# A change to a kernel

A Trainium2 kernel in Tile. Each change is traced through the code before it is run; then its result is given, and at the end why.

## The inputs

From the reference program:

~~~python
kernel_name = 'mk_perceiver_d1_seqx_r2_819b60'
~~~

The reference program's inputs, by name, type and shape:

~~~text
x: float32 [4, 128, 2048]
pos_BxS: int32 [4, 128]
ctx_1024: float32 [4, 2048, 512]
L0_xattn_attn_read_w: float32 [512, 3, 4]
L0_xattn_attn_read_g: float32 [1536]
L0_xattn_attn_read_b: float32 [1536]
L0_xattn_qkv_w: float32 [3, 512, 512]
L0_xattn_attn_wod_w: float32 [520, 512]
L0_xattn_attn_wab_w: float32 [112, 512]
L0_xattn_attn_wab_b: float32 [112]
L0_xattn_attn_du_w: float32 [512, 8]
L0_xattn_attn_du_b: float32 [512]
L0_xattn_mlp_read_w: float32 [512, 2, 4]
L0_xattn_mlp_read_g: float32 [1024]
L0_xattn_mlp_read_b: float32 [1024]
L0_xattn_mlp_wod_w: float32 [520, 2048]
L0_xattn_mlp_wab_w: float32 [112, 2048]
L0_xattn_mlp_wab_b: float32 [112]
L0_xattn_mlp_du_w: float32 [512, 8]
L0_xattn_mlp_du_b: float32 [512]
L0_attn_scales_q: float32 [16, 4096]
L0_attn_scales_k: float32 [16, 1024]
L0_attn_scales_v: float32 [16, 1024]
L0_attn_scales_o: float32 [32, 2048]
L0_attn_qw_q: int32 [2048, 4096]
L0_attn_qw_k: int32 [2048, 1024]
L0_attn_qw_v: int32 [2048, 1024]
L0_attn_qw_o: int32 [4096, 2048]
L0_ffn_base_w: float32 [2048, 2048]
L0_ffn_base_b: float32 [2048]
L0_ffn_A: float32 [64, 2048]
L0_ffn_B: float32 [16, 2048, 64]
L0_ffn_router_w: float32 [16, 2048]
~~~

## The kernel

This version passes the check below. Parts that the changes do not touch are left out, as marked.

~~~python
import collections
import functools
import heapq
import itertools
import math
import operator
from contextlib import ExitStack, contextmanager
import numpy as np
import concourse.bass as bass
import concourse.tile as tile
from concourse import mybir
from concourse.masks import make_causal_mask, make_identity
# ... lines 13 to 19 left out
P = 128
B, S = 4, 128
T = B * S
# ... lines 23 to 36 left out
OUT_LATE = 0.3
EAGER_LAST = 1.0
OUT_AT, OUT_SPAN = 4.3, 1.5
CHAIN, CHAIN_MAX = 0.1, 1.0
ORD2 = "pvsg"
BWQ = 6
SPANS = ((0.35, 0.8), (0.05, 0.75))
BU = 6
BA = 2
NSC = 5
LAST = 0
LN3 = (0, 0.25, 0.5, 0.7)
LD = 0.4
BEFORE = 2
NW3 = 4
NS3 = 8
AHEAD_3 = 5
FIRST_W, FIRST_AT = 1, 2.0
BX, BW, BS2, BSL = 12, 8, 11, 5
ORD1 = ("tensor", "vector", "scalar", "gpsimd")
TV = ()
MIX_P = (1, 3)
SWITCH = 0.2
TILES = 3.0
TAB_A = (True, False)
# ... lines 62 to 67 stand in the diff
    "base13": -477, "base14": 9, "base15": -96, "base16": 1, "base19": -5, "base2": -665, "base20": -64,
    "base22": 17, "base23": -26, "base24": -125, "base25": 45, "base26": 70, "base27": -436, "base28": 53,
    "base30": -225, "base31": -44, "base32": -3, "base34": 73, "base35": -163, "base4": 30, "base5": -455,
    "base6": 382, "base7": 131, "base8": 18, "base9": 30, "bn0": 447, "bn1": -286, "bn2": -65, "bn3": 123,
    "bn3_0": 37, "bn3_1": -40, "bn3_10": -546, "bn3_11": 17, "bn3_12": 5, "bn3_13": 18, "bn3_14": 6,
    "bn3_15": 10, "bn3_16": -26, "bn3_17": 65, "bn3_18": -473, "bn3_2": 80, "bn3_20": -38, "bn3_21": -229,
    "bn3_22": 31, "bn3_24": -14, "bn3_25": -9, "bn3_26": -60, "bn3_27": 33, "bn3_28": -94, "bn3_29": -26,
    "bn3_3": -327, "bn3_30": 3, "bn3_31": -12, "bn3_4": -1, "bn3_5": 49, "bn3_6": -443, "bn3_7": 137,
    "bn3_8": -470, "bn3_9": -194, "bn4": 1846, "bn5": -481, "bn6": -11, "conv0": 30, "conv1": 92, "conv2": 235,
    "conv3": 211, "conv4": -236, "conv5": -1301, "decay0": 55, "decay1": 51, "decay10": -1040, "decay11": -715,
    "decay12": -156, "decay13": 4, "decay14": -185, "decay15": 25, "decay2": -16, "decay3": -625, "decay4": 121,
    "decay5": 16, "decay6": -159, "decay7": -43, "decay8": -688, "decay9": -52, "diag0": -206, "diag1": -5,
    "diag10": -419, "diag11": -209, "diag2": -69, "diag3": -146, "diag5": 40, "diag6": -71, "diag7": -123,
    "diag9": 2, "divide0": 18, "divide1": 16, "divide10": 76, "divide12": 8, "divide13": 177, "divide14": 122,
    "divide15": 11, "divide2": -1, "divide3": -91, "divide5": 125, "divide6": -29, "divide7": 66, "divide8": 19,
    "divide9": 25, "early0": -42, "early1": -62, "early10": 193, "early11": 88, "early12": 194, "early13": 143,
    "early14": -21, "early15": 253, "early16": -145, "early17": 37, "early18": 131, "early19": 124,
    "early2": 34, "early20": 104, "early21": 120, "early22": 34, "early23": 37, "early24": -3, "early25": -13,
    "early26": -452, "early3": -135, "early4": -75, "early5": -154, "early6": -52, "early7": 4, "early8": 42,
    "early9": 95, "enter0": -499, "enter10": -271, "enter11": -260, "enter12": 69, "enter13": 55, "enter14": 71,
    "enter15": -7, "enter16": -120, "enter17": -176, "enter18": -355, "enter19": -4, "enter2": -468,
    "enter20": -184, "enter21": 188, "enter22": 31, "enter23": -180, "enter24": -1267, "enter25": -399,
    "enter26": 25, "enter27": -2, "enter28": -31, "enter29": -103, "enter3": -510, "enter30": -92,
    "enter31": 112, "enter3_0": 78, "enter3_1": 131, "enter3_2": 8, "enter3_3": -543, "enter3_4": 1213,
# ... lines 92 to 176 left out
    "bn3_": 10, "conv": 20, "decay": -5, "decay12": -3, "divide": 110, "enter10": -160, "gated19": -3,
    "gated31": 10, "mix": 75, "mix10": -3, "mix14": -3, "mix15": -80, "mix3": -10, "mix5": -10, "mix6": -20,
    "out_m1": 10, "parts": -160, "parts10": 80, "product10": -3, "product5": -160, "rope2": -40,
    "rows": 160, "scores0": 160, "scores1": 40, "scores2": 40, "select": -5, "select3": 80, "split": -10,
    "spread": -15, "spread20": -40, "spread8": 20, "stat": 120, "stat2": -40, "turn1_": 20, "turn1_10": 40,
    "turn1_3": -10, "turn2_4": 320, "turn3_14": -160, "turn4_0": -10, "turn4_2": 160, "turn4_6": -3,
    "turn5": 20, "values4": -320, "vend": -40, "z2": 320,
}
ZD = (2,)
E, RK = 16, 64
TWO_PI_1 = 6.28125
TWO_PI_2 = float(np.float32(0.0019340515136718750))
TWO_PI_3 = float(np.float32(2 * math.pi - TWO_PI_1 - 0.0019340515136718750))
MAGIC = 12582912.0
PI_IN = float(np.nextafter(np.float32(math.pi), np.float32(0)))
MASKED = -1e30
ROOT_1, ROOT_2 = 32.0 ** -0.25, 128.0 ** -0.25
class Plan:
    TIME = {
        "dma": (0.4, 3.6), "swap": (0.7, 3.6), "block": (0.457, 0.43), "evict_v": (0.662, 0.85),
        "evict_s": (0.575, 0.77), "add": (1.26, 1.38), "reduce": (0.6, 0.72), "exp": (0.575, 0.62), "exps": (2.3, 2.5), "divides": (1.2, 1.36),
        "root": (0.2, 0.26), "divide": (0.3, 0.46), "scores": (1.12, 1.3), "turn": (0.46, 0.6),
        "values": (0.89, 1.1), "half": (0.233, 0.43), "less_v": (0.39, 0.58), "less_s": (0.34, 0.53), "lessadd": (0.70, 0.84), "copy": (0.5, 0.65), "low": (0.61, 0.75),
        "copy_w": (0.85, 1.0), "low_w": (1.0, 1.2),
        **{"conv%d" % n: (0.1 + 0.107 * n, 0.26 + 0.107 * n) for n in range(1, 7)},
    }
    class Op:
        __slots__ = ("engine", "time", "emit", "rank", "needs", "takes", "gives", "out", "at", "end", "chain", "twins", "add")
    def __init__(self, room):
        self.room, self.ops, self.last_block, self.adds = dict(room), [], None, 0
    def op(self, engine, kind, emit, rank, needs=(), takes=None, gives=(), chain=None):
        o = Plan.Op()
        time = self.TIME.get(kind) or self.TIME[kind + "_" + engine]
        o.engine, o.time, o.emit, o.rank, o.takes, o.gives = engine, time, emit, rank, takes, list(gives)
        o.needs, o.out, o.at, o.end, o.chain, o.twins, o.add = len(set(map(id, needs))), [], 0.0, math.inf, chain, (), None
        for n in {id(n): n for n in needs}.values():
            n.out.append(o)
        if kind in ("block", "half"):
            self.last_block = len(self.ops)
        self.ops.append(o)
        return o
    def either(self, sum_, scale, add):
        add.out = sum_.out
        sum_.twins, scale.twins, add.twins = (scale, add), (sum_,), (sum_,)
        scale.add = add
        return sum_
    def run(self):
        free = dict.fromkeys("pvsgS", 0.0)
        room, order, ready = self.room, {id(o): i for i, o in enumerate(self.ops)}, {e: [] for e in free}
        events, now, n = [], 0.0, 0
        for o in self.ops:
            if not o.needs:
                ready[o.engine].append(o)
        while n < len(self.ops):
            moved = False
            for e, todo in ready.items():
                if free[e] > now + 1e-9:
                    continue
                best = None
                for o in todo:
                    if o.add and (free["v"] - now + 0.66 * sum(bool(x.twins) for x in ready["v"]) + 0.19 + TURN
                                  < max(0.77, free["g"] - now + 1.26 * (self.adds - 0.5)) + 1.38):
                        continue
                    if o.at <= now + 1e-9 and (o.takes is None or room[o.takes] > 0):
                        late = min(max(o.chain.end - now - o.time[1], 0.0), CHAIN_MAX) if o.chain else 0.0
                        cost = o.rank + CHAIN * late, order[id(o)]
                        if best is None or cost < least:
                            best, least = o, cost
                if best is None:
                    continue
                todo.remove(best)
                best.emit()
                moved, n = True, n + 1
                if best.add or e == "v":
                    for o in best.twins:
                        n, o.needs = n + 1, -1
                        if o in ready[o.engine]:
                            ready[o.engine].remove(o)
                if best.add:
                    self.adds += 1
                elif e == "g" and best.twins:
                    self.adds -= 1
                    best.twins[0].end = now + best.time[1]
                if best.takes:
                    room[best.takes] -= 1
                free[e], best.end = now + best.time[0], now + best.time[1]
                heapq.heappush(events, (free[e], n, None))
                heapq.heappush(events, (now + best.time[1], n, best))
            if moved:
                continue
            assert events, "nothing can start"
            now, _, done = heapq.heappop(events)
            if done is None:
                continue
            for tag in done.gives:
                room[tag] += 1
            for o in done.out:
                if o.needs < 0:
                    continue
                o.needs -= 1
                o.at = max(o.at, now)
                if o.needs == 0:
                    ready[o.engine].append(o)
class Recorded(Exception):
    pass
class Deferred:
    ENGINES = ("tensor", "vector", "scalar", "gpsimd", "sync")
    class Call:
        __slots__ = (
            "engine", "name", "args", "kwargs", "rank", "index", "needs", "out", "soon", "at", "end", "uses", "cost",
            "lock", "part", "group", "part_of",
        )
    class Engine:
        def __init__(self, owner, name):
            self.owner, self.name = owner, name
        def __getattr__(self, what):
            real = getattr(getattr(self.owner.nc, self.name), what)
            if not self.owner.on or what == "engine":
                return real
            return lambda *a, **k: self.owner.add(self.name, what, a, k)
    def __init__(self, tc, plan):
        self.tc, self.nc, self.on, self.plan = tc, tc.nc, False, plan
        self.calls, self.part, self.history, self.tiles, self.names = [], 0, {}, [], {}
        self.group, self.shift = None, 0
        self.phase, self.table, self.entered, self.masks = [], None, None, {}
        for e in self.ENGINES:
            setattr(self, e, Deferred.Engine(self, e))
    @contextmanager
    def step(self, group, by):
        before, self.group, self.shift = (self.group, self.shift), group, by
        yield
        self.group, self.shift = before
# ... lines 309 to 315 stand in the diff
    def where(self, ap):
        dims = list(ap.ap)
        step = dims[0][0]
        p0, f0 = divmod(ap.offset, step)
        key = (f0, tuple(map(tuple, dims[1:])))
        m = self.masks.get(key)
        if m is None:
            m = 1
            for stride, count in reversed(dims[1:]):
                if stride == 1 and m == 1:
                    m = (1 << count) - 1
                elif stride:
                    m = functools.reduce(operator.or_, (m << stride * j for j in range(count)))
            m <<= f0
            self.masks[key] = m
        return p0, p0 + dims[0][1], m
    def add(self, engine, name, args, kwargs):
        c = Deferred.Call()
        c.engine, c.name, c.args, c.kwargs, c.index, c.part = engine, name, args, kwargs, len(self.calls), self.part
        self.calls.append(c)
        c.group = self.group
        if self.plan:
            return
        c.rank, c.out, c.soon, c.at, c.end, c.uses = c.index * 1.000001 - self.shift, [], [], 0.0, None, []
        aps = [(k, a) for k, a in list(enumerate(args)) + list(kwargs.items()) if isinstance(a, bass.AP)]
        writes = [a for k, a in aps if k in (0, "out", "accum_out")]
        reads = [a for k, a in aps if k not in (0, "out", "accum_out")]
        if name == "matmul" and not kwargs.get("start", True):
            reads.append(writes[0])
        needs = {}
        for write, ap in [(False, a) for a in reads] + [(True, a) for a in writes]:
            if ap.space == bass.MemoryType.DRAM:
                continue
            p0, p1, m = self.where(ap) if ap.space == bass.MemoryType.SB else (0, P, 1)
            past = self.history.setdefault(ap.tensor.name, [])
            for o, w, q0, q1, n in past:
                if (write or w) and o is not c and q0 < p1 and p0 < q1 and m & n:
                    needs[id(o)] = o
            if write:
                past[:] = [h for h in past if not (p0 <= h[2] and h[3] <= p1 and h[4] | m == m)]
            past.append((c, write, p0, p1, m))
            t = self.names.get(ap.tensor.name)
            if t is not None:
                if t not in c.uses:
                    c.uses.append(t)
                    self.tiles[t][2] += 1
        if engine == "scalar":
            kind = self.table_of(name, args)
            if kind and kind != self.table:
                for o in self.phase:
                    needs[id(o)] = o
                self.phase, self.table, self.entered = [], kind, c
            if kind:
                if self.entered is not c:
                    needs[id(self.entered)] = self.entered
                self.phase.append(c)
        c.needs = list(needs.values())
# ... lines 373 to 380 left out
    def price(self, c, reads, writes):
# ... lines 382 to 385 left out
        psum = any(a.space == bass.MemoryType.PSUM for a in reads + writes)
        big = [a for a in reads if size(a) >= 16]
        few = sum(1 for a in reads if size(a) == 1 and wide > 1)
        if c.engine == "tensor":
# ... lines 390 to 392 left out
            elif reads[0].dtype == F32R:
# ... lines 394 to 396 left out
            c.part_of = reads[0].shape[0] < P or writes[0].shape[0] < P
# ... lines 398 to 400 left out
        if c.engine == "sync":
            kb = size(writes[0]) * (writes[0].shape[0] if writes[0].space != bass.MemoryType.DRAM else 128) * 4e-3
            return (0.33 + max(0.0, kb / 300.0 - 0.33), kb / 300.0 + 2.0), False
        if c.engine == "gpsimd":
# ... lines 405 to 411 left out
        if c.engine == "scalar":
# ... lines 413 to 430 left out
    def issue(self, order):
        self.on, self.part = False, self.part + 1
        if not self.plan:
            return
        kinds = {getattr(self.nc, e).engine for e in order}
        calls, self.calls = self.calls, self.calls[:0]
        base = self.plan[2][self.part - 1]
        with self.tc.manual_schedule(engines=kinds) if kinds else ExitStack():
            for i in self.plan[0][self.part - 1]:
                c = calls[i - base]
                getattr(getattr(self.nc, c.engine), c.name)(*c.args, **c.kwargs)
    def solve(self):
# ... lines 443 to 446 left out
        place, queue, room = [0] * len(self.tiles), {}, {}
        tag_of, users, held = [t[0] for t in self.tiles], [t[2] for t in self.tiles], set()
        for tag, bufs, _ in self.tiles:
            room.setdefault(tag, collections.deque(range(bufs)))
        for c in sorted(calls, key=lambda c: c.rank):
            for n in c.uses:
                if n not in held:
                    held.add(n)
                    queue.setdefault(tag_of[n], collections.deque()).append(n)
        held.clear()
        for c in calls:
            for o in c.needs:
                (o.soon if o.engine == c.engine == "tensor" else o.out).append(c)
            c.needs = len(c.needs)
            if not c.needs:
                todo[c.engine].append(c)
        free = dict.fromkeys(self.ENGINES, 0.0)
        now, done, events, port, wants, tick, part = 0.0, 0, [], 0.0, None, itertools.count(1), 0
        same, part_of = None, False
        while done < len(calls):
            moved = False
            for e, ready in todo.items():
                if free[e] > now + 1e-9:
                    continue
                best, last = None, same if e == "tensor" else ()
                for c in ready:
                    rank = c.rank - (1e6 if c.group == last else 0)
                    if c.at > now + 1e-9 or c.part > part or best is not None and rank >= least:
                        continue
                    if all(n in held or room[tag_of[n]] and queue[tag_of[n]][0] == n for n in c.uses):
                        best, least = c, rank
                if best is None:
                    continue
                if best.lock:
                    if port > now + 1e-9:
                        wants = e
                        heapq.heappush(events, (port, -next(tick), None))
                        continue
                    if wants not in (None, e):
                        wants = None
                        heapq.heappush(events, (now + 1e-3, -next(tick), None))
                        continue
                    wants, port = None, now + best.cost[0]
                ready.remove(best)
                order[part].append(best.index)
                done, moved, left[part] = done + 1, True, left[part] - 1
                if not left[part]:
                    part += 1
                for n in best.uses:
                    if n not in held:
                        held.add(n)
                        place[n] = room[tag_of[n]].popleft()
                        queue[tag_of[n]].popleft()
                turn = 0.0
                if e == "tensor":
                    turn = SWITCH if best.part_of != part_of else 0.0
                    same, part_of = best.group, best.part_of
                free[e], best.end = now + best.cost[0] + turn, now + best.cost[1] + turn
                heapq.heappush(events, (free[e], 2 * next(tick), best))
                heapq.heappush(events, (best.end, 2 * next(tick) + 1, best))
# ... lines 507 to 512 left out
            for n in c.uses if k % 2 else ():
                users[n] -= 1
                if not users[n]:
                    room[tag_of[n]].append(place[n])
            for o in c.out if k % 2 else c.soon:
                o.needs -= 1
                o.at = max(o.at, now)
                if not o.needs:
                    todo[o.engine].append(o)
        raise Recorded((order, place, base), now)
class Ring:
    def __init__(self, nc, pool, bufs):
        self.nc, self.pool, self.bufs = nc, pool, bufs
    def tile(self, shape, dtype, tag, name, bufs=None):
        return self.nc.tile(self.pool, shape, dtype, tag, name, bufs or self.bufs)
@with_exitstack
def tile_kernel(ctx: ExitStack, tc: tile.TileContext, io: dict, plan):
    nc = Deferred(tc, plan)
    PSUM = bass.MemoryType.PSUM
    const = ctx.enter_context(tc.tile_pool(name="const", bufs=1))
    big = ctx.enter_context(tc.tile_pool(name="big", bufs=1))
    def over(ap, n):
        return ap.unsqueeze(1).to_broadcast([ap.shape[0], n, ap.shape[1]])
    def heads(ap):
        return ap.rearrange("p (h k) -> p h k", k=P)
    def param(name, shape):
        t = const.tile(shape, F32, tag=name, name=name)
# ... lines 540 to 542 left out
    def ahead(step):
# ... lines 544 to 546 left out
        by = AHEAD_BY.get(f"{step}{n}", AHEAD_BY.get(step, 0))
        return tc.high_priority(by) if by else ExitStack()
    def in_order(names):
        kinds = {"p": nc.tensor, "v": nc.vector, "s": nc.scalar, "g": nc.gpsimd}
        return tc.manual_schedule(engines={kinds[n].engine for n in names}) if names else ExitStack()
    TMPS = {"acc": 3, "kT": 2, "qT": 3, "v": 2, "soft": 2, "softT": 2, "swap": 2, "scaled": NSC}
# ... lines 553 to 572 left out
    R = big.tile([P, KT, T], F32, tag="R", name="R")
# ... lines 574 to 584 left out
    def rstd(pool, var):
        r = pool.tile(list(var.shape), F32, tag="rstd", name="rstd", bufs=6)
        nc.gpsimd.tensor_scalar(r, var, 1e-5, None, ALU.add)
        nc.gpsimd.tensor_tensor(r, r, minus_half[:, : r.shape[1]], ALU.pow)
# ... lines 589 to 593 left out
    class Norm:
# ... lines 595 to 597 left out
        def enter(self, b):
            stats = self.tiny.tile([P, HT, 6], F32, tag="stats", name="stats")
            tok = []
            for t in range(HT):
                with ahead("bn3_"):
# ... lines 603 to 608 left out
                    tok.append(tp)
            with ahead("root3_"):
                mv = self.tiny.tile([P, 2], F32, tag="mv", name="mv")
                nc.vector.bn_aggr(mv, stats.rearrange("p t s -> p (t s)"))
                rs = rstd(self.tiny, mv[:, 1:2])
                nm = self.tiny.tile([P, 1], F32, tag="nmr", name="nmr")
                nc.vector.scalar_tensor_tensor(nm, mv[:, 0:1], -1.0, rs, ALU.mult, ALU.mult)
            with ahead("enter3_"):
                self.z[b] = z = [self.tile() for _ in range(HT)]
                for t in range(HT):
                    if self.grouped:
                        dst = z[t].rearrange("p (i c k) -> p c i k", c=C, k=32)
                        src = tok[t].rearrange("p (c i k) -> p c i k", c=C, k=32)
                    else:
                        dst, src = z[t], tok[t]
                    if t in ZD:
                        nc.vector.tensor_scalar(dst, src, rs, nm, ALU.mult, ALU.add)
                    else:
                        nc.scalar.activation(dst, src, AF.Identity, scale=rs, bias=nm)
        def leave(self, b):
            z = self.z.pop(b)
            bs = slice(b * S, (b + 1) * S)
            for q in range(HT):
                with ahead("turn4_"):
                    tp = self.ps_out()
                    for i in range(4):
                        src = z[q][:, i * P : (i + 1) * P] if self.grouped else z[i][:, q * P : (q + 1) * P]
# ... lines 636 to 642 stand in the diff
        nc.on = True
        hold = Ring(nc, one.enter_context(tc.tile_pool(name="hold", bufs=1)), 1)
        par = one.enter_context(tc.tile_pool(name="par", bufs=1))
        ring = Ring(nc, one.enter_context(tc.tile_pool(name="ring", bufs=1)), 1)
        keep = Ring(nc, one.enter_context(tc.tile_pool(name="keep", bufs=1)), 1)
        tiny = Ring(nc, one.enter_context(tc.tile_pool(name="tiny", bufs=1)), 6)
        early = ExitStack()
        pre = Ring(nc, early.enter_context(tc.tile_pool(name="pre", bufs=1, side="right")), 1)
        temp = [pre, BS2]
        HS = T // 2
        TB = 64
        ALL = slice(None)
        def half(hf):
            return slice(hf * HS, (hf + 1) * HS)
        def slots(pool, tag, bufs, shape, dt=F32):
            return pool.tile(list(shape), dt, tag=tag, name=tag, bufs=bufs)
        def shared(shape, dt=F32):
            return slots(keep, "Y", 8, shape, dt)
        def wt(shape=(P, T), dt=F32):
            return slots(temp[0], "s2", temp[1], shape, dt)
        def short(shape, dt=F32):
            return slots(pre, "X", BX, shape, dt)
        def heavy(shape):
            return slots(ring, "W", BW, shape, F32R)
        def param1(name, shape, pool=par):
            t = pool.tile(shape, F32, tag=name, name=name)
# ... lines 669 to 672 left out
        def at(pair, *index):
# ... lines 674 to 678 left out
        def parts(w, shape, tile_of, on):
            hi, lo = (tile_of([P, 2 * T])[:, : w.shape[1]] for _ in range(2))
# ... lines 681 to 683 left out
            return tuple(a.rearrange("p (a b) -> p a b", b=shape[-1]) for a in (hi, lo))
        def weight(src, shape, tile_of, on):
            return parts(fetch(src, math.prod(shape)), shape, tile_of, on)
# ... lines 687 to 735 left out
        class Read:
# ... lines 737 to 767 left out
            def stat(self):
                mv = tiny.tile([P, 2, 2], F32, tag="mv2", name="mv2")
                tok = []
                with ahead("stat"):
                    for b in range(2):
# ... lines 773 to 782 left out
                        tok.append(tp)
# ... lines 784 to 815 left out
        def diagonals(name, n_out, o):
            out = []
            for t2 in range(2):
# ... lines 819 to 826 left out
                out.append(d)
# ... lines 828 to 849 left out
        def spread_1(r):
# ... lines 851 to 855 left out
            for f in range(2):
# ... lines 857 to 865 left out
                out.append(t)
# ... lines 867 to 887 left out
        class Project:
            def __init__(self, hf, o, read):
                self.hf, self.o, self.read = hf, o, read
            def product(self):
# ... lines 892 to 894 left out
                for j2 in range(2):
                    with ahead("product"):
                        pq = ps_p()
                        for k in range(HT):
                            w = w_qkv[o][k // 2]
                            if o == 2:
                                three(
                                    pq, at(y, ALL, k, slice(j2 * S, (j2 + 1) * S)), at(w, ALL, k % 2),
# ... lines 903 to 907 left out
                        for i in range(2):
                            j = 2 * j2 + i
                            for k in range(HT):
                                w = w_qkv[o][k // 2]
                                three(
                                    pq[:, half(i)], at(w, ALL, k % 2, slice(j * P, (j + 1) * P)),
                                    at(y, ALL, k), k == 0, k == HT - 1,
# ... lines 915 to 917 left out
                    self.raw.append(raw)
# ... lines 919 to 984 left out
        class Write:
# ... lines 986 to 1013 left out
            def select(self):
                rows = [(self.sp, 0), (self.sp, 1), (self.sp, 2), (self.ab, 3)], [(self.rec, c) for c in range(3)]
                self.tables = []
                for n, srcs in enumerate(rows):
                    with ahead("select"):
                        banks = []
                        for i in range(0, len(srcs), 2):
# ... lines 1021 to 1025 left out
                            banks.append(pa.rearrange("p (a s) -> p a s", s=HS)[:, : min(2, len(srcs) - i)])
                        if self.tab:
                            t = self.tab([P, len(srcs), HS])
                            for i, pa in enumerate(banks):
                                nc.scalar.copy(t[:, 2 * i : 2 * i + pa.shape[1]], pa)
                            banks = [t]
                    self.tables.append(banks)
            def decays(self, t):
                delta = self.delta[t // 2][:, t % 2, :]
                r3 = r4[:, 0:3, t, half(self.hf)]
                with ahead("decay"):
# ... lines 1037 to 1043 left out
                    for i, table in enumerate(self.tables[1]):
                        x = e[:, n * i : n * i + table.shape[1]]
# ... lines 1046 to 1079 left out
        if True:
# ... lines 1081 to 1084 left out
            for b in range(B):
                next(norm)
# ... lines 1087 to 1126 left out
        def product_a(hf, out, w):
            for k in range(HT):
                three(out, w(k), at(att[hf].out, ALL, k), k == 0, k == HT - 1)
        def out_a(hf, t2):
            with ahead("out_a"):
                po = ps_p()
                for i in range(2):
                    cols = slice((2 * t2 + i) * P, (2 * t2 + i + 1) * P)
                    product_a(hf, po[:, half(i)], lambda k: at(wod_a[k // 2], ALL, k % 2, cols))
# ... lines 1136 to 1140 left out
        def rows_a(hf):
            pc = ps_p()
            with ahead("rows_a"):
                product_a(hf, pc[:, :HS], lambda k: at(wcat_a, ALL, k))
# ... lines 1145 to 1182 left out
        acc = ps1.tile([P, T], F32, tag="acc", name="acc")
# ... lines 1184 to 1186 left out
        def gate_in(hf, p):
# ... lines 1188 to 1190 left out
            for o in range(2):
                with ahead("gated"):
                    pg.append(ps_p())
                    for i in range(2):
                        for k in range(HT):
                            three(
                                pg[o][:, half(i)], at(w2[o], ALL, k, slice(i * P, (i + 1) * P)),
                                at(ys[hf, o].out, ALL, k), k == 0, k == HT - 1,
# ... lines 1199 to 1208 left out
        def M(hf, p):
# ... lines 1210 to 1213 left out
            return at(N, ALL, slice(2 * p, 2 * p + 2), half(hf))
        m0 = {}
        def low(hf, p):
            with ahead("low"):
                w = weight(io["w_cat_m"][p], (2, P), lambda shape: slots(late, "wcat", 2, [P, 2 * P], F32R), nc.vector)
                for i in range(2):
                    m = 2 * p + i
                    three(acc[:, half(hf)], at(w, ALL, i), at(M(hf, p), ALL, i), m == 0, m == MT - 1)
        def add_x(src, r):
            with ahead("add_x"):
                xf = slots(hold, "st", 3, [P, r.shape[1], HS])
# ... lines 1225 to 1234 left out
        early.close()
        nc.on = True
        norm = ctx.enter_context(tc.tile_pool(name="norm", bufs=1, side="right"))
        N.extend(norm.tile([P, KT, T], F32R, tag=tag, name=tag) for tag in ("Nh", "Nl"))
        late = Ring(nc, one.enter_context(tc.tile_pool(name="late", bufs=1)), 1)
        fa = ctx.enter_context(tc.tile_pool(name="fa", bufs=1, side="right"))
        first_sum = fa.tile([P, EARLY, T], F32, tag="w3", name="first_sum")
        temp[:] = [late, BSL]
        def out_m(hf, t2):
            po = ps_p()
            for i in range(2):
                t = 2 * t2 + i
                for j in range(2):
                    with ahead("load_od"):
                        w = weight(io["w_od_m"][t][:, j * 2 * T : (j + 1) * 2 * T], (8, P), heavy, nc.vector)
                    with ahead("out_m"):
                        for k in range(8):
                            m = 8 * j + k
                            three(po[:, half(i)], at(w, ALL, k), at(M(hf, m // 2), ALL, m % 2), m == 0, m == MT - 1)
# ... lines 1254 to 1262 left out
        def chain(hf):
            w = writes[hf]
            w.rows(acc[:, half(hf)])
# ... lines 1266 to 1283 left out
        chain(0)
# ... lines 1285 to 1317 left out
                    else:
                        part = both if i + j == 0 else wt()
                        for k in range(2):
                            nc.scalar.activation(part[:, half(k)], pm[:, half(k)], AF.Copy, scale=scales[k])
                        if i + j:
                            nc.gpsimd.tensor_tensor(both, both, part, ALU.add)
            if j:
                with ahead("early"):
                    nc.gpsimd.tensor_tensor(both[:, half(0)], both[:, half(0)], both[:, half(1)], ALU.add)
        start = [lambda u=u, j=j: begin(u, j) for u in range(EARLY) for j in range(2)]
        chain(1)
        for t2 in range(2):
            o = out_m(1, t2)
            for i in range(2):
                writes[1].write(2 * t2 + i, o[i])
            start.pop(0)()
        for b in (2, 3):
            norm_2.enter(b)
            start.pop(0)()
        for b in (2, 3):
            norm_2.leave(b)
            start.pop(0)()
        nc.issue(ORD1)
        return cos2, sin2, base_b, s_h, fa, first_sum
    with ExitStack() as one:
# ... lines 1343 to 1352 stand in the diff
        gw, gq, ga = (two.enter_context(tc.tile_pool(name=n, bufs=1)) for n in ("gw", "gq", "ga"))
# ... lines 1354 to 1362 stand in the diff
        ))
        op = plan.op
        ev = {}
        class Stream:
            def __init__(self, src, order, rank, step):
                self.src, self.ready, self.w, self.left = src, {}, {}, {}
                n = (len(order) + 5) // 6
                for c in range(n):
                    a, b = len(order) * c // n, len(order) * (c + 1) // n
                    self.chunk(order[a:b], rank + a * step - LEAD)
            def chunk(self, blocks, rank):
                lo, n = min(blocks), len(blocks)
                box = {}
                def load():
                    box["wi"] = gw.tile([P, 6 * P], I32, tag="wi", name="wi", bufs=4)
                    nc.sync.dma_start(out=box["wi"][:, : n * P], in_=self.src[:, lo * P : (lo + n) * P])
                def convert():
                    w = gq.tile([P, 6 * P], F32R, tag="wq", name="wq", bufs=BWQ)
                    nc.scalar.activation(w[:, : n * P], box["wi"][:, : n * P], AF.Copy, bias=-8.0)
                    for i in range(n):
                        self.w[lo + i] = w[:, i * P : (i + 1) * P]
                got = op("S", "dma", load, rank - DMA_LEAD, takes="wi")
                done = op("s", "conv%d" % n, convert, rank, [got], takes="wq", gives=["wi"])
                left = [n]
                for i in blocks:
                    self.ready[i] = done
                    self.left[i] = left
            def block(self, i, rank, hi_lo, after, how, kind, cols=ALL):
# ... lines 1391 to 1393 left out
                def mul():
                    hi, lo = hi_lo()
                    box["pm"] = pm = ps_u()[:, cols]
                    nc.tensor.matmul(pm, self.w[i], hi, start=True, stop=False)
                    nc.tensor.matmul(pm, self.w[i], lo, start=False, stop=True)
                m = op("p", "block" if cols == ALL else "half", mul, rank, [self.ready[i], *after], takes="u", gives=[] if left[0] else ["wq"], chain=kind[0] if kind else None)
                return how(box, m, rank, kind)
        def take_d(acc, s, part=""):
            def how(box, m, rank, before):
                return op(
                    "v", "less" if part else "evict", lambda: nc.vector.scalar_tensor_tensor(acc(), box["pm"], s, acc(), ALU.mult, ALU.add),
                    rank, [m, *before], gives=["u"],
                )
            return how
        def take_p(acc, s, part=""):
            def how(box, m, rank, before):
                def scale():
                    box["t"] = t = tmp("scaled")[:, : acc().shape[1]]
                    nc.scalar.activation(t, box["pm"], AF.Copy, scale=s)
                sc = op("s", "less" if part else "evict", scale, rank, [m], takes="scaled", gives=["u"])
                return op(
                    "g", part + "add", lambda: nc.gpsimd.tensor_tensor(acc(), acc(), box["t"], ALU.add),
                    rank, [sc, *before], gives=["scaled"],
                )
            return how
        def take(acc, s):
            def how(box, m, rank, before):
                ways = [w(acc, s)(box, m, rank, before) for w in (take_d, take_p)]
                return plan.either(ways[0], plan.ops[-2], ways[1])
            return how
        def take_first(acc, s, part=""):
            def how(box, m, rank, before):
                return op(
                    "s", "less" if part else "evict", lambda: nc.scalar.activation(acc(), box["pm"], AF.Copy, scale=s),
                    rank, [m], takes=None if part else "acc", gives=["u"],
# ... lines 1429 to 1432 left out
        def project(u):
# ... lines 1434 to 1436 left out
            for g in range(KT):
                rank = u + (
# ... lines 1439 to 1442 left out
                def acc(u=u):
                    if u not in accs:
                        accs[u] = first_sum[:, u, :] if begun else tmp("acc")
                    return accs[u][:, cols]
                how = (take_first if g == 0 else take_p if g < NP and u else take_d)(acc, s, part)
                last = st.block(
                    g, rank, lambda g=g: (Nh[:, g, cols], Nl[:, g, cols]), [], how, [last] if last else [], cols
                )
            return last
        def turn_key(u, last, tag, put):
# ... lines 1453 to 1467 left out
            rank = u + 2 - 1
            d = op("S", "swap", swap, rank, [last], takes="swap")
            c = op("g", "add", cos, rank, [last, d], takes=tag, gives=["acc"] if u >= EARLY else [])
            n = op("g", "add", sin, rank, [d, c])
            return op("g", "add", add, rank, [c, n], gives=["swap"])
        def value(u, last, g):
            box = {}
            def turn():
                box["tp"] = tp = ps_a()
                acc = accs.pop(u)
                for b in range(B):
                    nc.tensor.transpose(tp[:, b * P : (b + 1) * P], acc[:, b * S : (b + 1) * S], ident)
# ... lines 1480 to 1482 left out
            t = op("p", "turn", turn, u + 1, [last], takes="a", gives=["acc"] if u >= EARLY else [])
            return op("s", "copy", copy, u + 1, [t], takes="v", gives=["a"])
        def attend(h, rank, key, query, val, final):
            box = {}
            blocks = [slice(b * S, (b + 1) * S) for b in range(B)]
            def scores():
                box["sc"] = sc = ps_a()
# ... lines 1490 to 1510 left out
            def turn():
                box["tp"] = tp = ps_a()
# ... lines 1513 to 1517 left out
            def values():
                box["po"] = po = ps_a()
# ... lines 1520 to 1526 left out
            r = rank - (EAGER if h < NH - 1 else EAGER_LAST)
            sc = op("p", "scores", scores, r, [key, query], takes="a", gives=["qT"] + (["kT"] if final else []))
# ... lines 1529 to 1531 left out
            if whole:
                last = op("s", "exps", lambda: [exp(b) for b in range(B)], r, [mx], takes="soft", gives=["a"])
            for b in range(0 if whole else B):
                last = op("s", "exp", lambda b=b: exp(b), r, [last], takes=None if b else "soft", gives=[] if b < B - 1 else ["a"])
# ... lines 1536 to 1540 left out
            t = op("p", "turn", turn, r, [last], takes="a", gives=["soft"])
            c = op("s", "copy", copy, r, [t], takes="softT", gives=["a"])
            v = op("p", "values", values, r, [c, val], takes="a", gives=["softT"] + (["v"] if final else []))
            h1 = op("s", "copy", high, r, [v], takes="oh")
            return op("v", "low", low, r, [h1], gives=["a"])
        def output(h, rank, ready):
            st = Stream(io["w_o"][h], range(KT), rank, OUT_SPAN / KT)
            for m in range(KT):
                acc = lambda m=m: R[:, m, :]
                s = s_o[:, h * KT + m : h * KT + m + 1]
                how = take(acc, s)
                last = st.block(
                    m, rank + OUT_SPAN * (m + 0.5) / KT, lambda h=h: outs[h], [ready], how,
# ... lines 1554 to 1556 left out
            plan.ops[plan.last_block].gives.append("oh")
        op("S", "dma", lambda: nc.sync.dma_start(out=s_o, in_=io["s_o"]), S_O_AT)
        done = {}
        for g in range(NKV):
# ... lines 1561 to 1563 left out
            for i in range(HEADS):
# ... lines 1565 to 1567 left out
                output(h, u + OUT_AT + 0.5 * i + OUT_LATE * max(0, h - NH + 5), ready)
                done[h] = ready
        M80 = RK + E
        soon = [(io["w_ar"][:, i * 8 * M80 : (i + 1) * 8 * M80], 8 * M80) for i in range(2)]
        soon += [(io["w_base"][0][:, i * 8 * P : (i + 1) * 8 * P], 8 * P) for i in range(FIRST_W)]
        for i, (src, n) in enumerate(soon):
            box = {}
            def load(src=src, n=n, box=box):
                box["w"] = fa.tile([P, 8 * P], F32, tag="w3", name="w3")[:, :n]
                nc.sync.dma_start(out=box["w"], in_=src)
            def high(n=n, box=box, i=i):
                box["hl"] = [fe.tile([P, n], F32R, tag=f"{t}{i}", name=f"{t}{i}") for t in ("fh", "fl")]
                nc.scalar.copy(box["hl"][0], box["w"])
                first_w.append(box["hl"])
            def low(box=box):
                nc.vector.tensor_tensor(box["hl"][1], box["w"], box["hl"][0].bitcast(F32), ALU.subtract)
            r = NU + FIRST_AT + 0.5 * i
            d = op("S", "dma", load, r, [done[NH - 4]], takes="w3")
            h = op("s", "copy_w", high, r, [d])
            op("v", "low_w", low, r, [h], gives=["w3"])
        with in_order(ORD2):
            if nc.plan:
                plan.run()
            else:
                first_w.extend(
# ... lines 1593 to 1604 stand in the diff
            with ahead("split3_"):
                return split_of(src, n)
        def split_of(src, n):
            w = ring.tile([P, 8 * P], F32, tag="w3", name="w3", bufs=2)[:, :n]
            nc.sync.dma_start(out=w, in_=src)
            wh = ring.tile([P, 8 * P], F32R, tag="w3h", name="w3h", bufs=NW3)[:, :n]
            wl = ring.tile([P, 8 * P], F32R, tag="w3l", name="w3l", bufs=NW3)[:, :n]
            split(wh, wl, w)
            return wh, wl
        def three(out, wh, wl, xh, xl, start, stop):
            nc.tensor.matmul(out, wh, xh, start=start, stop=False)
            nc.tensor.matmul(out, wh, xl, start=False, stop=False)
            nc.tensor.matmul(out, wl, xh, start=False, stop=stop)
        lr = ff.tile([P, B, RK + E], F32, tag="lr", name="lr")
        norm = Norm(
            False, ps_q, ps_q, lambda: ring.tile([P, T], F32, tag="scaled", name="scaled", bufs=NS3), Ring(nc, ff, 4)
        )
        M80 = RK + E
        w_ar = first_w[:2]
        lrT = ff.tile([M80, T], F32, tag="lrT", name="lrT")
        def low(cols):
            with ahead("low3_"):
                pr = ps_q()[:M80, : T // 2]
                for k in range(KT):
                    wh, wl = (w[:, k % 8 * M80 : (k % 8 + 1) * M80] for w in w_ar[k // 8])
                    three(pr, wh, wl, Nh[:, k, cols], Nl[:, k, cols], k == 0, k == KT - 1)
                nc.scalar.copy(lrT[:, cols], pr)
        def tok(name, n=E):
            return ff.tile([P, B, n], F32, tag=name, name=name)
# ... lines 1634 to 1652 left out
        def routed():
# ... lines 1654 to 1657 left out
            iot_i = ff.tile([P, B, E], I32, tag="iot_i", name="iot_i")
# ... lines 1659 to 1669 left out
            for n in range(2):
                m, eq, first_, one = tok(f"m{n}", 1), tok(f"eq{n}"), tok(f"first{n}", 1), tok(f"one{n}")
# ... lines 1672 to 1691 left out
        zh = ff.tile([P, E * RK // P, T], F32R, tag="zh", name="zh")
        zl = ff.tile([P, E * RK // P, T], F32R, tag="zl", name="zl")
# ... lines 1694 to 1696 left out
                    zf = ring.tile([P, E * RK], F32, tag="w3", name="z", bufs=2)
# ... lines 1698 to 1735 left out
        while len(ready) < AHEAD_3:
            ready.append(base(len(ready), ps_q()))
        experts_in(comb)
        for m in range(KT):
            finish(m, ready.pop(0))
            while m + len(ready) + 1 < KT and len(ready) < 3:
                ready.append(base(m + len(ready) + 1, ps_q()))
        nc.issue(ORD1)
        if not nc.plan:
            nc.solve()
def _layout(a):
    n = {}
    ca = np.ascontiguousarray
    def feats(w, axis):
        w = np.moveaxis(w, axis, 0)
        w = w.reshape((HT, P, C) + w.shape[1:])
        return np.moveaxis(np.moveaxis(w, 2, 0), (0, 1, 2), (axis, axis + 1, axis + 2))
    def rows(w):
        return w.reshape(-1, P, w.shape[1]).transpose(1, 0, 2)
# ... lines 1755 to 1761 left out
    inv1 = (np.float32(1) / np.float32(10000) ** (np.arange(16, dtype=np.float32) / half)).astype(np.float32)
    inv2 = (np.float32(1) / np.float32(10000) ** (np.arange(0, 128, 2, dtype=np.float32) / np.float32(128))).astype(np.float32)
# ... lines 1764 to 1772 left out
    def low_rank(low, ab):
        z = np.zeros((8,) + ab.shape[1:], ab.dtype)
# ... lines 1775 to 1795 left out
    def by_group(q, k, v, split):
        q, k, v = (split(w).reshape((NKV, -1) + split(w).shape[1:]) for w in (q, k, v))
        return np.concatenate([k, v, q], 1).reshape((NU,) + q.shape[2:])
# ... lines 1799 to 1813 left out
def kernel(**inputs):
# ... lines 1815 to 1817 left out
    def program(plan):
        nc = bacc.Bacc("TRN2", target_bir_lowering=False, num_devices=1, dynamic_dma_scratch_size=SCRATCH)
        io = {
            k: nc.dram_tensor(f"in_{k}", v.shape, mybir.dt.from_np(v.dtype), kind="ExternalInput").ap()
# ... lines 1822 to 1824 left out
        with tile.TileContext(nc) as tc:
            tile_kernel(tc, io, plan)
# ... lines 1827 to 1829 left out
    except Recorded as first:
        nc = program(first.args[0])
# ... lines 1832 to 1834 left out
~~~

## The check

Each version is built for the chip and then run in the instruction-level simulator with its race detector on. The run must end, and the outputs must be finite and agree with the reference within bounds. A version can fail by a data race, a semaphore race, a deadlock, NaN or inf, wrong values, a read of memory that it has not written, or a refusal by the build. The simulator fills memory that was never written with NaN and refuses most reads of bytes that still belong to an earlier tile. Tile gives a tile its slot at its first write; tiles of one tag take their slots in the order in which the code first writes them, while other ready work may be reordered; a deadlock over slots is found when the kernel is built.

## Change 1, to the kernel above

~~~diff
--- before.py
+++ after.py
@@ -62,6 +62,7 @@
 K0 = 2
 EARLY, EARLY_D = 3, ((1, 2), (1, 4), (1, 5), (1, 7), (2, 2), (2, 4), (2, 5), (2, 7))
 SCRATCH = 1024
+BANKS = {"p": 0, "acc": 7, "q": 0, "u": 0, "a": 6}
 RANKS = {
     "add_x0": -255, "add_x1": -392, "add_x2": -371, "add_x3": -320, "add_x4": -281, "add_x5": 320,
     "add_x6": -473, "add_x7": -387, "add_x8": -552, "add_x9": -489, "base0": 108, "base11": -220, "base12": 23,
@@ -309,7 +310,8 @@
     def tile(self, pool, shape, dtype, tag, name, bufs):
         n = len(self.tiles)
         place = self.plan[1][n] if self.plan and n < len(self.plan[1]) else n % bufs
-        t = pool.tile(shape, dtype, tag=f"{tag}{place}", name=name, bufs=1)
+        real = f"bank{BANKS[tag] + place}" if tag in BANKS else f"{tag}{place}"
+        t = pool.tile(shape, dtype, tag=real, name=name, bufs=1)
         self.tiles.append([(id(pool), tag), bufs, 0])
         self.names[t.tensor.name] = n
         return t
@@ -636,7 +638,8 @@
                         nc.tensor.transpose(tp[:, i * P : (i + 1) * P], src, ident)
                     split(N[0][:, 4 * q : 4 * q + 4, bs], N[1][:, 4 * q : 4 * q + 4, bs], heads(tp))
     first = ExitStack()
-    ps1 = Ring(nc, first.enter_context(tc.tile_pool(name="ps1", bufs=1, space=PSUM)), 1)
+    banks = ctx.enter_context(tc.tile_pool(name="banks", bufs=1, space=PSUM))
+    ps1 = Ring(nc, banks, 1)
     def ps_p():
         return ps1.tile([P, T], F32, tag="p", name="ps_p", bufs=7)
     def part_1(one):
@@ -1343,10 +1346,13 @@
         cos2, sin2, base_b, s_h, fa, first_sum = part_1(one)
     tiny = ctx.enter_context(tc.tile_pool(name="tiny", bufs=4))
     Nh, Nl = N
+    turns = {"u": itertools.cycle(range(BU)), "a": itertools.cycle(range(BA))}
+    def bank(tag):
+        return banks.tile([P, T], F32, tag=f"bank{BANKS[tag] + next(turns[tag])}", name=f"ps_{tag}", bufs=1)
     def ps_u():
-        return ps.tile([P, T], F32, tag="u", name="ps_u", bufs=BU)
+        return bank("u")
     def ps_a():
-        return ps.tile([P, T], F32, tag="a", name="ps_a", bufs=BA)
+        return bank("a")
     fe = ctx.enter_context(tc.tile_pool(name="fe", bufs=1, side="right"))
     first_w = []
     with ExitStack() as two:
@@ -1354,9 +1360,6 @@
         s_o = ga.tile([P, NH * KT], F32, tag="s_o", name="s_o")
         def tmp(tag):
             return ga.tile([P, T], F32, tag=tag, name=tag, bufs=TMPS[tag])
-        first.close()
-        second = ExitStack()
-        ps = second.enter_context(tc.tile_pool(name="ps", bufs=1, space=PSUM))
         ALL = slice(0, T)
         plan = Plan(dict(
             w3=1, u=BU, a=BA, wi=4, wq=BWQ, oh=3, **{k: n for k, n in TMPS.items() if k != "scaled"}, scaled=NSC
@@ -1593,12 +1596,11 @@
                     [fe.tile([P, n], F32R, tag=f"{t}{i}", name=f"{t}{i}") for t in ("fh", "fl")]
                     for i, (_, n) in enumerate(soon)
                 )
-        second.close()
     halves = [slice(i * T // 2, (i + 1) * T // 2) for i in range(2)]
-    with tc.tile_pool(name="ff", bufs=1) as ff, tc.tile_pool(name="ps3", bufs=1, space=PSUM) as ps3:
+    with tc.tile_pool(name="ff", bufs=1) as ff:
         nc.on = True
         ring = Ring(nc, ff, 1)
-        ps3 = Ring(nc, ps3, 1)
+        ps3 = Ring(nc, banks, 1)
         def ps_q():
             return ps3.tile([P, T], F32, tag="q", name="ps_q", bufs=8)
         def split_w(src, n):
~~~

### Trace

1. The hunks in order.
- Hunk 1 adds `BANKS = {"p": 0, "acc": 7, "q": 0, "u": 0, "a": 6}`.
- Hunk 2: `Deferred.tile` gives a tag found in `BANKS` the Tile tag `bank{BANKS[tag] + place}`; other tags keep `f"{tag}{place}"`.
- Hunk 3 replaces pool `ps1` (on `first`) with one PSUM pool `banks` on `ctx`, open to the kernel's end.
- Hunk 4: `ps_u` and `ps_a` take tiles from `banks` through two cycles, each tag with `bufs=1`.
- Hunk 5 removes `first.close()`, `second` and pool `ps`.
- Hunk 6 removes `second.close()` and pool `ps3`; `ps_q` takes its tiles from `banks`.

2. PSUM space. Each tile is `[P, T]` F32 with T = 4 × 128 = 512, so 2048 bytes per partition, one bank.
- Part 1: `p` has `bufs=7`, places 0..6, giving bank0..bank6. `acc` has one buffer, place 0, giving bank7.
- Part 2: `u` cycles 0..5 (bank0..bank5); `a` gives 6 + {0, 1} (bank6, bank7).
- Part 3: `q` has `bufs=8`, giving bank0..bank7.
The union is 8 tags × 2 KiB = 16384 bytes. The Trainium skill, PSUM — Partial Sum Buffer, gives 8 banks of 2 KiB per partition, so the pool fits exactly. Each earlier pool also held 8 banks (7+1, 6+2, 8), so no printed part has a ninth PSUM tag that would now push the total over.

3. Does the `tag in BANKS` test catch an SBUF tile? Only tiles made through `Ring` reach `Deferred.tile`. The printed Ring tags are `Y`, `s2`, `X`, `W`, `st`, `wcat`, `mv2`, `stats`, `mv`, `nmr`, `rstd`, `w3`, `w3h`, `w3l`, `scaled`. None is a key. `tmp("acc")` runs `ga.tile(...)` on a plain pool and keeps its tag. The tags used in the omitted lines of part 1 cannot be checked. A hit there would rename within that tile's own pool with places still distinct, and could clash only if two such tags shared one pool.

4. Planner bookkeeping. `self.tiles.append([(id(pool), tag), bufs, 0])` keeps the logical tag. The keys become (banks, "p"), (banks, "acc") and (banks, "q"), three separate rooms as before. The `solve` result does not depend on the real tag. `bank()` calls `banks.tile` directly, so `self.tiles` gains no entries and the indices into `plan[1]` stay aligned across both passes. In the recording pass `plan.run()` is skipped (`if nc.plan:`), so the cycles advance only in the building pass, starting from 0.

5. Tile names. `history` and `names` are keyed on `t.tensor.name`. The names `ps_p`, `acc`, `ps_q` are unchanged, and `ps_u`/`ps_a` come out of `f"ps_{tag}"` as before. The dependency keys do not move.

6. Fixed rotation in part 2. Previously six `u` slots formed a free pool. Now the n-th `ps_u()` must wait for tile n−6 to be released: tiles 0..5 take bank0..5, tile 6 takes bank0, tile 13 takes bank1, and so on to the last block. Can tile n−6's reader be queued behind something that waits for tile n?
- `mul` calls `ps_u()` at emission, so tile n is written by an op emitted after tile n−6's matmuls.
- The planner guarantees only `room["u"] > 0`, meaning some earlier tile has been released in its model. That need not be tile n−6. Evictions go to `v` (`take_d`) or `s` (`take_p`, `take_first`) and can finish out of order.
- So tile n−6's eviction may be emitted after tile n's matmul, which then stalls on the tensor queue until that eviction runs.

7. Does that stall close a cycle? It does only if the late eviction, or an op ahead of it on its engine, needs tile n's matmul or a later tensor op.
- `take_d` needs `[m, *before]`, where `before` is the previous eviction into the same accumulator. That chain runs on `v`, `g` and `s` (`take_first`, and the scale of `take_p`) from older matmuls.
- An op emitted ahead of it on `v` could be the eviction of tile n itself. In the plan that requires tile n−6's eviction to stay unemitted through six matmuls (0.457 each, about 2.7) plus tile n's completion, and then lose on rank or still not be ready.
- In `project`, ranks rise with `g` and successive updates of the accumulator chain through `last`, so within one unit a `take_d` eviction of tile n depends on the older one; the scale of a `take_p` needs only its own matmul.
- Across streams (`project` against `output`) ranks differ. A `take_p` scale also needs `takes="scaled"` (5 slots), and `take_first` needs `takes="acc"` (3 slots). Either can hold back one eviction while newer tiles pass on the same engine.
- `take_first` stalled for an `acc` slot is the weakest case. The slot returns from `value.turn`, a tensor op, or from `turn_key.cos`. If six more blocks are emitted before that `turn`, the sixth waits on the bank, the bank waits on the eviction, the eviction waits on `acc`, and `acc` waits on `turn`, queued behind the sixth block.
- The ranks that decide this (lines 1439 to 1442) are left out. With three `acc` slots, `turn` at rank u+1 and unit u+3's first block near rank u+3, the slot is normally back well before.

8. The `a` rotation with two banks is tighter. Tile n waits for tile n−2, while `room["a"] > 0` proves only that at most one of the earlier tiles is still held.
- Hold times differ. `scores` holds through the reduce and `exps` (`gives=["a"]` at the last exp). `turn` holds through one `copy`, and `values` through `high` and `low`.
- Possible sequence: head h `scores` on bank6, then `value.turn` on bank7, its `copy` frees a room, and the next `a` user is sent to bank6 while the exps are pending.
- That user stalls the tensor queue. The exps need `sc`, `mx` and a `soft` slot, which comes from an older head's `turn`.
- If that older `turn` is the stalled op, it waits on exps that need `soft`. With `soft` = 2, one slot is still free unless two softmaxes await their turns. Head ranks are spaced by unit, so three heads in flight at once is not shown.
- On `s`, the stalled op's `copy` could be emitted before the exps only if those stay unready for over 0.6 after two further tensor ops. `mx` waits on a busy `v`, so this is possible but not certain.

9. Removed pool closes. The hand-over between parts now rests on tag release. Bank7 passes from `acc` (last read in `chain(1)`) to the second `a` tile, and `bufs=1` makes the new write wait for those readers. Part 1 is fully issued by `nc.issue(ORD1)` before part 2 is traced, and part 2 before part 3, so first writes per tag follow trace order. Within part 1, `place[n] = room[...].popleft()` hands a place over only after `users[n]` reaches 0, and tiles are created in code order but first written in plan order, unchanged from before.

10. Stale contents. `mul` opens with `start=True`, `three` gets `k == 0` as `start`, and transposes overwrite. The written-bits of the previous owner are therefore cleared before accumulation, and readers touch the columns just written. Pool order is also sound: `banks` enters `ctx` before `one` and closes after it.

11. Weighing. Space fits exactly, the renaming is collision-free on the printed tags, and reuse across parts is ordered by `bufs=1` release. No fault is certain. The possible one is a slot deadlock at build from the fixed rotation, most plausibly on bank6/bank7 (step 8), then on `u` with a delayed `take_first` (step 7). Both need an emission order that the printed ranks do not force. The riskiest new access is a `ps_a()` write into a bank whose previous tile still has pending readers; `bufs=1` in `bank()` orders it, turning the overlap into a stall. The forecast is a pass, with deadlock as the main alternative.

Verdict before the run: it passes the check (chance of passing: 62 in 100).

### Result

The version deadlocked.

~~~text
DeadlockException: Deadlock detected!
Tile w3_12803 (needed by I-12804, InstDMACopy from kernel.py::1580) is waiting for a slot of tag 'w3' (without tag= or offset=, a tile's tag is its name) of pool 'fa' (bufs=1); all of that tag's slots are held by w3_12704.
Tile wi_5632 (needed by I-5633, InstDMACopy from kernel.py::1381) is waiting for a slot of tag 'wi' (without tag= or offset=, a tile's tag is its name) of pool 'gw' (bufs=4); all of that tag's slots are held by wi_5414, wi_5458, wi_5500, wi_5520.
Tile ps_a_5591 (needed by I-5592, InstMatmult from kernel.py::1524) is waiting for a slot of tag 'bank7' of pool 'banks' (bufs=1); all of that tag's slots are held by ps_a_5528.
If the tiles on a line above must be live at the same time, raise bufs= for their tag or give some of them another tag.
  line 1833, in kernel: nc = program(first.args[0])
  line 1827, in program: with tile.TileContext(nc) as tc:
~~~

## Trying a fix

Step 8 found it: `ps_a_5591`, needed by the `InstMatmult` at line 1524 inside `values`, waits for `bank7`, held by `ps_a_5528`. The `wi` and `w3` lines likely follow. Any released slot must serve; `u`, rotated alike (step 6), needs the same cure.

~~~diff
--- before.py
+++ after.py
@@ -63,5 +63,5 @@
 EARLY, EARLY_D = 3, ((1, 2), (1, 4), (1, 5), (1, 7), (2, 2), (2, 4), (2, 5), (2, 7))
 SCRATCH = 1024
-BANKS = {"p": 0, "acc": 7, "q": 0, "u": 0, "a": 6}
+BANKS = {"ps_p": 0, "acc": 7, "ps_q": 0}
 RANKS = {
     "add_x0": -255, "add_x1": -392, "add_x2": -371, "add_x3": -320, "add_x4": -281, "add_x5": 320,
@@ -311,6 +311,8 @@
         n = len(self.tiles)
         place = self.plan[1][n] if self.plan and n < len(self.plan[1]) else n % bufs
-        real = f"bank{BANKS[tag] + place}" if tag in BANKS else f"{tag}{place}"
-        t = pool.tile(shape, dtype, tag=real, name=name, bufs=1)
+        real, slots = f"{tag}{place}", 1
+        if name in BANKS:
+            real, slots = ("u", BU) if BANKS[name] + place < BU else ("a", BA)
+        t = pool.tile(shape, dtype, tag=real, name=name, bufs=slots)
         self.tiles.append([(id(pool), tag), bufs, 0])
         self.names[t.tensor.name] = n
@@ -1347,11 +1349,8 @@
     tiny = ctx.enter_context(tc.tile_pool(name="tiny", bufs=4))
     Nh, Nl = N
-    turns = {"u": itertools.cycle(range(BU)), "a": itertools.cycle(range(BA))}
-    def bank(tag):
-        return banks.tile([P, T], F32, tag=f"bank{BANKS[tag] + next(turns[tag])}", name=f"ps_{tag}", bufs=1)
     def ps_u():
-        return bank("u")
+        return banks.tile([P, T], F32, tag="u", name="ps_u", bufs=BU)
     def ps_a():
-        return bank("a")
+        return banks.tile([P, T], F32, tag="a", name="ps_a", bufs=BA)
     fe = ctx.enter_context(tc.tile_pool(name="fe", bufs=1, side="right"))
     first_w = []
~~~

Tags `u` with 6 slots and `a` with 2 again fill 8 banks in the one pool, and any released slot serves, as `room` counts. In parts 1 and 3 the planned places leave at most 6 tiles live in `u` and 2 in `a`, `acc` included. The new risk is the first-write order that each shared tag imposes, also across parts; the printed first writes are all tensor operations in issue order. A pass is likelier than another deadlock. Chance of passing: 82 in 100.

The patched version passed the check.

The pass confirms that the deadlock went away once any released slot of `u` or `a` can serve a new tile; the patched version was not run on a chip. The patch cures the fault for the check and keeps the single pool `banks`. It gives up one tag per bank: in parts 1 and 3 the planned place now picks only the tag. The `u` change and the test on `name` were not run alone. That any released slot "must" serve is too strong: giving each new tile the slot that the planner freed would also match its count.

## Why change 1 failed

The deciding rule, from the code and the message: a single-slot tag frees only after its holder's readers run, so no reader may sit behind the waiter in a fixed order, directly or through what that reader waits for on other engines. `with in_order(ORD2)` fixes that order on four engines. Before the change, `bufs=BA` and `bufs=BU` gave a new tile any free slot, which is what the count `room[o.takes] > 0` in `Plan.run` models. The message names the waiter and the holder, but not the op that took `ps_a_5528` or the reader that keeps it. The ranks of `attend` and most of `values` are left out, so the link that closes the cycle is not shown.

On a chip. The build stops while the instructions are being ordered, so no program exists and nothing reaches a chip.

The trace in hindsight. Step 8 reached the mechanism, then closed on "possible but not certain". Step 11 concluded, with the cycles of steps 7 and 8 still open, that `bufs=1` was "turning the overlap into a stall".

No step quoted `with in_order(ORD2)`, which enters `tc.manual_schedule` for all four compute engines. That fixed order gives Tile no way to move the holder's readers ahead of the waiter. The rotation broke the match with the planner's count on two banks taken three times per `attend` and once per `value`, so deadlock should have ranked first.

Step 8 tested the `soft` slot and the `copy` on `s`. It did not test `values` as the stalled op, although the waiting matmul lies there; its `high` queues on `s` with the exps and its `low` on `v` with the evictions. Step 8's claim that the `copy` could precede the exps "only if those stay unready" is too narrow: when `s` frees with both ready, the planner's `cost` decides, and single `exp` ops leave `s` free at 0.575 before the next is ready at 0.62. Step 7's `u` suspicion does not appear in the message and was not run alone. The space sum of step 2 holds, and the patched version fills the same 8 banks as 6 + 2.

To carry over. When a multi-slot tag is split into single-slot tags under a manually fixed instruction order, check that each new tile gets a slot that the planner actually freed, or that nothing which the slot's release waits for is queued behind the new tile's first write. A round-robin assignment is sure to match the planner's count only if tiles are released in the order they were taken.
